# A change to a kernel

A Trainium2 kernel in raw Bass. Each change is traced through the code before it is run; then its result is given, and at the end why.

## The inputs

From the reference program:

~~~python
kernel_name = 'mk_decoder_preln_d2_seqx_r8_129f4d'
~~~

The reference program's inputs, by name, type and shape:

~~~text
x: float32 [8, 128, 256]
ctx_2048: float32 [8, 128, 256]
L0_attn_wq_sem: float32 [256, 1024]
L0_attn_wk_sem: float32 [256, 1024]
L0_attn_wq_geo: float32 [256, 1024]
L0_attn_wk_geo: float32 [256, 1024]
L0_attn_wv: float32 [256, 2048]
L0_attn_wo: float32 [2048, 256]
L0_attn_gate_logit: float32 [16]
L0_ffn_w1: float32 [1024, 256]
L0_ffn_w2: float32 [256, 1024]
L1_attn_Wq: float32 [2048, 256]
L1_attn_Wk: float32 [2048, 256]
L1_attn_Wv: float32 [2048, 256]
L1_attn_Wg: float32 [2048, 256]
L1_attn_Wo: float32 [256, 2048]
L1_attn_Ws1: float32 [16, 256]
L1_attn_Ws2: float32 [1024, 16]
L1_attn_bs2: float32 [1024]
L1_attn_g_norm_weight: float32 [128]
L1_ffn_wq_gate: int32 [704, 256]
L1_ffn_s_gate: float32 [704]
L1_ffn_wq_up: int32 [704, 256]
L1_ffn_s_up: float32 [704]
L1_ffn_wq_down: int32 [256, 704]
L1_ffn_s_down: float32 [256]
~~~

## The kernel

This version passes the check below. Parts that the changes do not touch are left out, as marked.

~~~python
import numpy as np
import concourse.bass as bass
from concourse import mybir
from contextlib import ExitStack
F32 = mybir.dt.float32
F32R = mybir.dt.float32r
BF16 = mybir.dt.bfloat16
I32 = mybir.dt.int32
ALU = mybir.AluOpType
ACT = mybir.ActivationFunctionType
AX = mybir.AxisListType
B, S, D = 8, 128, 256
# ... lines 13 to 31 left out
def hold(eng, sem, pair, per, off, k):
    value = after(pair, per, off, k)
    if isinstance(value, int) and value <= 0:
        return
    eng.wait_ge(sem, value)
# ... lines 37 to 109 left out
def decoder(nc, a, out):
    outer = ExitStack()
    with outer:
# ... lines 113 to 192 left out
        def semantic_attention(st):
# ... lines 194 to 247 left out
            with nc.Block() as block:
# ... lines 249 to 265 left out
                def _(pool):
# ... lines 267 to 270 left out
                    def step(p, c, proj, attn, tail, more):
# ... lines 272 to 274 left out
                        def times_sine(e):
                            hold(pool, halves_swapped, p, 2, c, e)
                            sw = by_batch(swapped[1][:, :])
                            pool.tensor_tensor(sw, sw, rope0[:, 2:3, :].to_broadcast([128, HB, S]), ALU.mult).then_inc(sine_done, 1)
# ... lines 279 to 292 left out
                        if proj:
                            times_sine(0)
# ... lines 295 to 298 left out
                        if proj:
                            times_sine(1)
# ... lines 301 to 311 left out
                def _(act):
# ... lines 313 to 325 left out
                    def step(p, c, proj, attn, tail, more):
# ... lines 327 to 353 left out
                        def swap_halves(e):
                            k = 2 * e + 1
                            hold(act, projected, p, 6, c, k)
                            hold(act, rotated, p, 4, c, k - 2)
                            if is_first(p, c) and e == 0:
                                act.wait_ge(cleared, 1)
                            bank, sw = proj_bank(c, k), swapped[1]
                            act.activation(sw[64:96, :], bank[96:128, :], ACT.Copy)
                            act.activation(sw[96:128, :], bank[64:96, :], ACT.Copy).then_inc(halves_swapped, 1)
# ... lines 363 to 365 left out
                        if proj:
                            swap_halves(0)
# ... lines 368 to 371 left out
                        if proj:
                            swap_halves(1)
# ... lines 374 to 399 left out
                def _(dve):
# ... lines 401 to 407 left out
                    def step(p, c, proj, attn, tail, more):
# ... lines 409 to 437 left out
                        def add_sine(k):
                            hold(dve, sine_done, p, 2, c, k // 2)
                            hold(dve, qk_read, p, 4, c, k)
                            dst = qk[c][k // 2][1]
                            dve.tensor_tensor(dst[64:128, :], dst[64:128, :], swapped[1][64:128, :], ALU.add).then_inc(rotated, 1)
# ... lines 443 to 456 left out
                        if proj:
                            rotate(1)
                            add_sine(1)
                        if tail:
# ... lines 461 to 463 left out
                        if tail:
                            residual(1)
                        if proj:
                            rotate(3)
                            add_sine(3)
# ... lines 469 to 476 left out
                def _(pe):
                    pe.wait_ge(const_in, 6 * 16)
                    norm.tensor(pe, 0, 0)
                    def step(p, c, proj, attn, tail, more):
                        h = 1 - c
                        def project_qk(k):
                            e, is_k = k // 2, k % 2
                            if c == 0 and k == 0:
                                pe.wait_ge(lo_done, p * 4 + 1)
                            if c == 0 and k == 2:
                                pe.wait_ge(lo_done, p * 4 + 3)
                            if isinstance(p, int) and p == 0 and k == 0:
                                pe.wait_ge(norm.lo_ready, 2 * c + 2)
                            if k < 2:
                                hold(pe, qk_read, p, 4, c - 1, 2 + k)
                            else:
                                hold(pe, v_evac, p, 2, c - 1, k - 2)
                            cols = slice(c * HN, (c + 1) * HN)
                            split_product(pe, proj_bank(c, k)[:, :],
                                          lambda kt: w4(w_hi)[:, kt, e, is_k, :], lambda kt: w4(w_lo)[:, kt, e, is_k, :],
                                          lambda kt: norm.hi[:, kt, cols], lambda kt: norm.lo[:, kt, cols]).then_inc(projected, 1)
# ... lines 498 to 549 left out
                        if proj:
                            project_qk(0)
                            project_qk(1)
# ... lines 553 to 565 left out
                        if tail:
                            project_out(0)
                        if proj:
                            project_qk(2)
                        if tail:
                            project_out(1)
                        if proj:
                            project_qk(3)
# ... lines 574 to 849 left out
        def slot_attention(st):
# ... lines 851 to 916 left out
            qz_evac = sem("a1_qz_evac")
            out_turned = sem("a1_out_turned")
            out_evac = sem("a1_out_evac")
            out_hi = sem("a1_out_hi")
            out_lo = sem("a1_out_lo")
            o_full = sem("a1_o_full")
            squared = sem("a1_squared")
            o_copied = sem("a1_o_copied")
            mean_done = sem("a1_mean")
            rms_done = sem("a1_rms")
            factored = sem("a1_factored")
            og_scaled = sem("a1_og_scaled")
            og_ready = [sem(f"a1_og{e}") for e in range(2)]
            summed = sem("a1_summed")
            added = sem("a1_added")
            with nc.Block() as block:
                @block.sync
                def _(sp):
                    with sp.Fori(1, PAIRS) as p:
                        sp.wait_ge(lo_done, p * 4)
                        sp.dma_start(w_raw[:, :], a["w1"][bass.ds(p, 1)].rearrange("o p n -> (o p) n")).then_inc(w_in, 16)
                    sp.wait_ge(lo_done, PAIRS * 4)
                    sp.dma_start(w_raw[:, 2048:2560], a["w1"][PAIRS][:, 2048:2560]).then_inc(w_in, 16)
                @block.gpsimd
                def _(pool):
                    norm.pool(pool, 3, 1)
                    def step(p, c, proj, attn, tail, more):
                        h = 1 - c
                        def split_low(i, ahead=0, count=None):
                            pool.wait_ge(hi_done, (p + ahead) * 4 + (i if count is None else count) + 1)
                            pool.tensor_tensor(part(w_lo, i), part(w_raw, i), part(w_hi, i).bitcast(F32), ALU.subtract).then_inc(lo_done, 1)
                        def scale_and_gate():
                            hold(pool, factored, p, 1, c - 2, 0)
                            pool.tensor_tensor(og[0][:, :, :], og[0][:, :, :], factor[:, 0, :].unsqueeze(2).to_broadcast([128, HB, 128]),
                                               ALU.mult).then_inc(og_scaled, 1)
                            hold(pool, gated, p, 4, c - 2, 3)
                            hold(pool, og_scaled, p, 1, c - 2, 0)
                            pool.tensor_tensor(og[0][:, :, :], og[0][:, :, :], gate[c][:, :, 0:128], ALU.mult).then_inc(og_ready[0], 1)
                        def output_low(e):
                            hold(pool, out_hi, p, 2, c - 2, e)
                            pool.tensor_tensor(ogT_lo[e][:, :], ogT[e][:, :], ogT_hi[e][:, :].bitcast(F32), ALU.subtract).then_inc(out_lo, 1)
                        def times_sine(k):
                            hold(pool, halves_swapped, p, 4, c, k)
                            sw = by_batch(swapped[k][:, :])
                            pool.tensor_tensor(sw, sw, rope1[:, 1:2, :].to_broadcast([128, HB, S]), ALU.mult).then_inc(sine_done, 1)
                        def weigh_slots():
                            hold(pool, ok_exp, p, 1, c - 1, 0)
                            hold(pool, qz_turned, p, 1, c - 2, 0)
                            pool.tensor_tensor(qz[:, :, :], ok[:, :, :], enz[h][:, :, :, :].rearrange("p b e m -> p (b e) m"),
                                               ALU.mult).then_inc(qz_ready, 1)
                        def rms_factor():
                            hold(pool, mean_done, p, 1, c - 1, 0)
                            pool.tensor_tensor(rms[:, :, :], mean_eps[:, :, :], norm.power[:, :].rearrange("p (e b) -> p e b", e=2),
                                               ALU.pow).then_inc(rms_done, 1)
                            hold(pool, rms_done, p, 1, c - 1, 0)
                            hold(pool, og_ready[1], p, 1, c - 2, 0)
                            pool.tensor_tensor(factor[:, :, :], rms[:, :, :], qinv[:, :, :].rearrange("p b e -> p e b"), ALU.mult).then_inc(factored, 1)
                        if tail and (proj or attn):
                            scale_and_gate()
                        if attn:
# ... lines 977 to 985 stand in the diff
                            if c == 1 and more:
                                split_low(S_QK0, 1)
                            times_sine(2)
                            times_sine(3)
                            if c == 1:
                                if more:
                                    split_low(S_QK1, 1)
                                split_low(S_OUT, 1, count=None if more else 0)
                        if tail and not proj and c == 0:
                            norm.pool(pool, 4, 0)
                        if attn:
                            rms_factor()
                    over_three(pool, PAIRS, step)
                @block.scalar
                def _(act):
                    norm.scalar(act, 1, 0)
                    act.wait_ge(gain_done, 1)
                    def copy_low_rank(c):
                        act.wait_ge(low_rank, c + 1)
                        if c:
                            act.wait_ge(s1_ready, c)
                        act.activation(s1_f[:, :], RANK[c][0:STACK, :], ACT.Identity,
                                       bias=one_rows[0:STACK, :]).then_inc(s1_evac, 1)
                        act.wait_ge(s1_evac, c + 1)
                        act.activation(s1T[:, c * HN:(c + 1) * HN], s1_f[:, :], ACT.Copy).then_inc(s1_hi, 1)
                    copy_low_rank(0)
                    def step(p, c, proj, attn, tail, more):
                        h = 1 - c
                        def split_high(i, ahead=0):
                            act.wait_ge(w_in, (p + ahead) * 16 + 16)
                            hold(act, projected, p, 8, 2 * ahead - 1, (1, 3, 4, 7)[i])
                            act.activation(part(w_hi, i), part(w_raw, i), ACT.Copy).then_inc(hi_done, 1)
                        def swap_halves(k):
                            hold(act, projected, p, 8, c, k)
                            hold(act, rotated, p, 4, c - 1, k)
                            bank, sw = PROJ[k % 3], swapped[k]
                            act.activation(sw[0:64, :], bank[64:128, :], ACT.Copy)
                            act.activation(sw[64:128, :], bank[0:64, :], ACT.Copy).then_inc(halves_swapped, 1)
                        def copy_vg(b):
                            hold(act, projected, p, 8, c, 4 + b)
                            hold(act, o_full, p, 2, c - 2, 1)
                            hold(act, gated, p, 4, c, b - 2)
                            act.activation(v[c][:, b, :], PROJ[(4 + b) % 3][:, 0:256], ACT.Copy)
                            act.activation(tanh[b % 2][:, :], PROJ[(4 + b) % 3][:, 256:512], ACT.Tanh, scale=0.5).then_inc(vg_evac, 1)
                        def exp_slots():
                            hold(act, clipped, p, 1, c, 0)
                            act.activation(esT[c][:, :], esT[c][:, :], ACT.Exp).then_inc(esT_ready, 1)
                        def copy_es():
                            hold(act, slots, p, 3, c, 1)
                            hold(act, ok_full, p, 1, c - 2, 0)
                            act.activation(es[c][:, :, :, :].rearrange("p b e m -> p (b e m)"), AUX[:, :], ACT.Copy).then_inc(es_copied, 1)
                            hold(act, slots, p, 3, c - 1, 2)
                            act.activation(es_hi[:, :], AUX[:, :], ACT.Copy).then_inc(es_copied, 1)
                        def exp_ok():
                            hold(act, ok_chain, p, 3, c - 1, 2)
                            act.activation(ok[:, :, :], ok[:, :, :], ACT.Exp).then_inc(ok_exp, 1)
                        def copy_qzT():
                            hold(act, qz_turned, p, 1, c - 1, 0)
                            hold(act, a_full, p, 4, c - 2, 3)
                            act.activation(qzT[:, :], MIX[:, :], ACT.Copy).then_inc(qz_evac, 1)
                        def copy_out(e):
                            hold(act, o_full, p, 2, c - 1, e)
                            hold(act, out_turned, p, 2, c - 2, e)
                            act.activation(og[e][:, :, :], by_batch(OO[:, :]), ACT.Copy).then_inc(o_copied, 1)
                            hold(act, q_inv, p, 2, c - 1, 1)
                            hold(act, mean_done, p, 1, c - 2, 0)
                            hold(act, o_copied, p, 2, c - 1, e)
                            for b in range(HB):
                                last = act.activation(OO[:, b * 128:(b + 1) * 128], OO[:, b * 128:(b + 1) * 128], ACT.Square,
                                                      scale=qinv[:, b, e:e + 1], accum_out=ssum[:, e, b:b + 1])
                            last.then_inc(squared, 1)
                        def copy_ogT(e):
                            hold(act, out_turned, p, 2, c - 2, e)
                            act.activation(ogT[e][:, :], MIX[:, :], ACT.Copy, scale=gain_half[:, :]).then_inc(out_evac, 1)
                        def output_high(e):
                            hold(act, out_evac, p, 2, c - 2, e)
                            act.activation(ogT_hi[e][:, :], ogT[e][:, :], ACT.Copy).then_inc(out_hi, 1)
                        if proj:
                            exp_slots()
                            swap_halves(0)
                        if attn:
# ... lines 1067 to 1082 stand in the diff
                            if c == 1 and more:
                                split_high(S_QK0, 1)
                            if is_first(p, c):
                                norm.scalar(act, 1, 1)
                                copy_low_rank(1)
                            swap_halves(2)
                            swap_halves(3)
                            if c == 1 and more:
                                split_high(S_QK1, 1)
                            copy_vg(0)
                        if attn:
                            copy_out(0)
                        if proj and c == 1:
                            split_high(S_OUT, 1)
                        if proj:
                            copy_vg(1)
                            copy_vg(2)
                        if attn:
                            copy_out(1)
                        if proj:
                            copy_vg(3)
                    over_three(act, PAIRS, step)
                @block.vector
                def _(dve):
                    norm.vector_stats(dve, 3, 1)
                    norm.vector_low(dve, 1, 0)
                    norm.vector_apply(dve, 3, 1)
                    def low_rank_low(c):
                        dve.wait_ge(s1_hi, c + 1)
                        low, cols = slice(2 * GROUP, STACK), slice(c * HN, (c + 1) * HN)
                        dve.tensor_tensor(s1T[low, cols], s1_f[low, :], s1T[low, cols].bitcast(F32), ALU.subtract).then_inc(s1_ready, 1)
                    low_rank_low(0)
                    def pick_weights(pair):
                        dve.tensor_copy(ws2_pair[:, :], ws2[:, bass.ds(pair * 128, 128)]).then_inc(picked, 1)
                    dve.wait_ge(ws2_done, 1)
                    pick_weights(0)
                    def step(p, c, proj, attn, tail, more):
                        h = 1 - c
                        def times_cosine(k):
                            hold(dve, halves_swapped, p, 4, c, k)
                            hold(dve, a_full, p, 4, c - 2, k // 2)
                            dve.tensor_tensor(by_batch(qk[c][k // 2][k % 2][:, :]), by_batch(PROJ[k % 3][:, :]),
                                              rope1[:, 0:1, :].to_broadcast([128, HB, S]), ALU.mult).then_inc(qk_read, 1)
                        def add_sine(k):
                            hold(dve, sine_done, p, 4, c, k)
                            hold(dve, qk_read, p, 4, c, k)
                            dst = qk[c][k // 2][k % 2]
                            dve.tensor_tensor(dst[:, :], dst[:, :], swapped[k][:, :], ALU.add).then_inc(rotated, 1)
                        keep = mask_t[:, :].unsqueeze(1).to_broadcast([128, HB, 128])
                        def causal_scores(e):
                            hold(dve, a_full, p, 4, c, e)
                            hold(dve, ok_full, p, 1, c - 1, 0)
                            dve.scalar_tensor_tensor(out=by_batch(aT[e][:, :]), in0=by_batch(AA[e][:, :]), scalar=128.0 ** -0.5,
                                                     in1=keep, op0=ALU.mult, op1=ALU.mult).then_inc(a_evac, 1)
                        def causal_weights(e):
                            hold(dve, a_full, p, 4, c - 1, 2 + e)
                            hold(dve, o_full, p, 2, c - 2, e)
                            dve.tensor_tensor(by_batch(w2T[e][:, :]), by_batch(AA[e][:, :]), keep, ALU.mult).then_inc(a_evac, 1)
# ... lines 1141 to 1150 left out
                                              ALU.subtract).then_inc(es_low, 1)
                        def invert_sum():
                            hold(dve, slots, p, 3, c, 2)
                            hold(dve, qz_ready, p, 1, c - 2, 0)
                            dve.reciprocal(enz[c][:, :, :, :].rearrange("p b e m -> p (b e m)"), AUX[:, :]).then_inc(enz_ready, 1)
                        def shift_ok():
                            hold(dve, ok_full, p, 1, c - 1, 0)
                            hold(dve, qz_ready, p, 1, c - 2, 0)
                            dve.tensor_tensor(ok[:, :, :], groups(MIX[:, :]), enz[h][:, :, :, :].rearrange("p b e m -> p (b e) m"),
                                              ALU.mult).then_inc(ok_chain, 1)
                            hold(dve, ok_chain, p, 3, c - 1, 0)
                            dve.tensor_reduce(okmax[:, :], ok[:, :, :], AX.X, ALU.max).then_inc(ok_chain, 1)
                            hold(dve, ok_chain, p, 3, c - 1, 1)
                            dve.tensor_tensor(ok[:, :, :], ok[:, :, :], okmax[:, :].unsqueeze(2).to_broadcast([128, 2 * HB, M]),
                                              ALU.subtract).then_inc(ok_chain, 1)
                        def sum_slots():
                            hold(dve, ok_exp, p, 1, c - 1, 0)
                            dve.tensor_reduce(qsum[:, :], ok[:, :, :], AX.X, ALU.add).then_inc(q_inv, 1)
                            hold(dve, q_inv, p, 2, c - 1, 0)
                            hold(dve, squared, p, 2, c - 2, 1)
                            hold(dve, factored, p, 1, c - 2, 0)
                            dve.reciprocal(qinv[:, :, :].rearrange("p b e -> p (b e)"), qsum[:, :]).then_inc(q_inv, 1)
                        def silu(b):
                            hold(dve, vg_evac, p, 4, c, b)
                            for e in range(2):
                                hold(dve, og_ready[e], p, 1, c - 2, 0)
                            dve.scalar_tensor_tensor(out=gate[c][:, b, :], in0=tanh[b % 2][:, :], scalar=1.0,
                                                     in1=PROJ[(4 + b) % 3][:, 256:512], op0=ALU.add, op1=ALU.mult).then_inc(gated, 1)
                        def scale_and_gate(e):
                            hold(dve, factored, p, 1, c - 2, 0)
                            hold(dve, gated, p, 4, c - 2, 3)
                            for b in range(HB):
                                last = dve.scalar_tensor_tensor(out=og[e][:, b, :], in0=og[e][:, b, :], scalar=factor[:, e, b:b + 1],
                                                                in1=gate[c][:, b, e * 128:(e + 1) * 128], op0=ALU.mult, op1=ALU.mult)
                            last.then_inc(og_ready[e], 1)
                        def mean():
                            hold(dve, squared, p, 2, c - 1, 1)
                            hold(dve, rms_done, p, 1, c - 2, 0)
                            dve.tensor_scalar(mean_eps[:, :, :], ssum[:, :, :], 1.0 / 128, EPS, ALU.mult, ALU.add).then_inc(mean_done, 1)
                        def residual(j):
                            hold(dve, summed, p, 2, c - 2, j)
                            xs = x[:, HB * c + 2 * j:HB * c + 2 * j + 2, :]
                            dve.tensor_tensor(xs, xs, OO[:, :].rearrange("p (b n) -> p b n", b=2), ALU.add).then_inc(added, 1)
                        if tail and not attn:
                            hold(dve, out_turned, p, 2, c - 3, 1)
                            scale_and_gate(0)
                            scale_and_gate(1)
                        if proj:
                            clip()
                        if attn:
                            shift_ok()
                        if tail and attn:
                            scale_and_gate(1)
                        if proj:
                            low_es()
                            times_cosine(0)
                            if is_first(p, c):
                                norm.vector_low(dve, 1, 1)
# ... lines 1209 to 1226 stand in the diff
                            add_sine(1)
                        if attn and not proj:
                            hold(dve, added, p, 2, c - 2, 1)
                            norm.vector_stats(dve, 4, 0)
                            mean()
                            norm.vector_apply(dve, 4, 0)
                        if proj:
                            times_cosine(3)
                            add_sine(2)
                            add_sine(3)
                            silu(0)
                            silu(1)
                            silu(2)
                        if proj:
                            causal_scores(0)
                            causal_scores(1)
                        if attn and proj:
                            mean()
                        if proj:
                            silu(3)
                    over_three(dve, PAIRS, step)
                @block.tensor
                def _(pe):
                    norm.tensor(pe, 3, 0)
                    def slot_rank(c):
                        pe.wait_ge(norm.lo_ready, HB + 2 * c + 2)
                        if c == 0:
                            pe.wait_ge(ws1_lo_done, 1)
                        cols = slice(c * HN, (c + 1) * HN)
                        split_product(pe, RANK[c][0:STACK, :], lambda kt: ws1_hi[:, kt, :], lambda kt: ws1_lo[:, kt, :],
                                      lambda kt: norm.hi[:, kt, cols], lambda kt: norm.lo[:, kt, cols]).then_inc(low_rank, 1)
                    slot_rank(0)
                    def step(p, c, proj, attn, tail, more):
                        h = 1 - c
                        def project_qk(k):
                            e, is_k = k // 2, k % 2
                            if c == 0 and k == 0:
                                pe.wait_ge(lo_done, p * 4 + 1)
                            if c == 0 and k == 2:
                                pe.wait_ge(lo_done, p * 4 + 2)
                            if k < 2:
                                hold(pe, gated, p, 4, c - 1, 2 + k)
                            elif k == 2:
                                hold(pe, gated, p, 4, c - 1, 1)
                            else:
                                hold(pe, qk_read, p, 4, c, 0)
                            cols = slice(c * HN, (c + 1) * HN)
                            split_product(pe, PROJ[k % 3][:, :],
                                          lambda kt: w4(w_hi)[:, kt, e, is_k, :], lambda kt: w4(w_lo)[:, kt, e, is_k, :],
                                          lambda kt: norm.hi[:, kt, cols], lambda kt: norm.lo[:, kt, cols]).then_inc(projected, 1)
                        def project_vg(b):
                            if c == 0 and b == 0:
                                pe.wait_ge(lo_done, p * 4 + 4)
                            if b < 3:
                                hold(pe, qk_read, p, 4, c, 1 + b)
                            else:
                                hold(pe, gated, p, 4, c, 0)
                            t0 = (c * HB + b) * S
                            split_product(pe, PROJ[(4 + b) % 3][:, :],
                                          lambda kt: norm.hi[:, kt, t0:t0 + S], lambda kt: norm.lo[:, kt, t0:t0 + S],
                                          lambda kt: wvg(w_hi)[:, kt, :], lambda kt: wvg(w_lo)[:, kt, :]).then_inc(projected, 1)
                        def slot_scores():
                            hold(pe, enz_ready, p, 1, c - 1, 0)
                            if isinstance(p, int) and p == 0:
                                pe.wait_ge(s1_ready, c + 1)
                            if c == 0:
                                pe.wait_ge(picked, p + 1)
                            pe.matmul(AUX[:, :], ws2_pair[:, :], s1T[:, c * HN:(c + 1) * HN],
                                      start=True, stop=True).then_inc(slots, 1)
                        def turn_slots():
                            hold(pe, esT_ready, p, 1, c, 0)
                            for b in range(HB):
                                cols = slice(b * S, (b + 1) * S)
                                last = pe.transpose(AUX[:, cols], esT[c][:, cols], ident[:, :])
                            last.then_inc(slots, 1)
                        def running_sum():
                            hold(pe, es_low, p, 1, c, 0)
                            pe.matmul(AUX[:, :], mask_r[:, :], es_hi[:, :], start=True, stop=False)
                            pe.matmul(AUX[:, :], mask_r[:, :], es_lo[:, :], start=False, stop=True).then_inc(slots, 1)
                        def scores(e):
                            hold(pe, rotated, p, 4, c, 2 * e + 1)
                            hold(pe, a_evac, p, 4, c - 1, 2 + e)
                            for b in range(HB):
                                cols = slice(b * S, (b + 1) * S)
                                last = pe.matmul(AA[e][:, cols], qk[c][e][1][:, cols], qk[c][e][0][:, cols], start=True, stop=True)
                            last.then_inc(a_full, 1)
# ... lines 1313 to 1318 stand in the diff
                                    at = (b * 2 + e) * M
                                    last = pe.matmul(MIX[:, at:at + M], aT[e][:, b * S:(b + 1) * S], es[h][:, b, e, :], start=True, stop=True)
# ... lines 1321 to 1327 stand in the diff
                        def out_of_slots(e):
                            hold(pe, qz_evac, p, 1, c - 1, 0)
                            hold(pe, esT_ready, p, 1, c - 1, 0)
                            hold(pe, a_evac, p, 4, c - 1, e)
                            rows = slice(e * M, (e + 1) * M)
                            for b in range(HB):
                                cols = slice(b * S, (b + 1) * S)
                                last = pe.matmul(AA[e][:, cols], esT[h][rows, cols], qzT[rows, cols], start=True, stop=True)
                            last.then_inc(a_full, 1)
                        def mix(e):
                            hold(pe, a_evac, p, 4, c - 1, 2 + e)
                            hold(pe, vg_evac, p, 4, c - 1, 3)
                            if e == 0:
                                hold(pe, added, p, 2, c - 2, 1)
                            else:
                                hold(pe, squared, p, 2, c - 1, 0)
                            for b in range(HB):
                                last = pe.matmul(OO[:, b * 128:(b + 1) * 128], w2T[e][:, b * S:(b + 1) * S],
                                                 v[h][:, b, e * 128:(e + 1) * 128], start=True, stop=True)
                            last.then_inc(o_full, 1)
# ... lines 1348 to 1356 stand in the diff
                                last = pe.transpose(MIX[:, b * S:(b + 1) * S], og[e][:, b, :], ident[:, :])
                            last.then_inc(out_turned, 1)
                        def project_out(j):
                            hold(pe, out_lo, p, 2, c - 2, 1)
                            if c == 0 and j == 0:
                                pe.wait_ge(lo_done, p * 4 + (3 if proj else 1))
                            if j:
                                hold(pe, added, p, 2, c - 2, 0)
                            else:
                                hold(pe, squared, p, 2, c - 2, 1)
                            for b in range(2):
                                t0 = (2 * j + b) * S
                                passes = [(o, w, e) for e in range(2) for o, w in ((ogT_hi, w_hi), (ogT_hi, w_lo), (ogT_lo, w_hi))]
                                for i, (o, w, e) in enumerate(passes):
                                    last = pe.matmul(OO[:, b * 256:(b + 1) * 256], o[e][:, t0:t0 + S], wo(w)[:, e, :],
                                                     start=(i == 0), stop=(i == len(passes) - 1))
                            last.then_inc(summed, 1)
                        if proj:
                            slot_scores()
                        if attn:
                            into_slots()
                        if proj:
                            project_qk(0)
                            turn_slots()
                            project_qk(1)
                        if is_first(p, c):
                            norm.tensor(pe, 3, 1)
                        if tail:
                            turn_out(0)
                        if proj:
# ... lines 1387 to 1414 stand in the diff
                        if proj:
                            scores(0)
                            scores(1)
                            project_vg(3)
                    over_three(pe, PAIRS, step)
        def causal_cross(st):
            sb = tensors(st, "x1_")
            HD = D // H
            GH = 4
            GROUPS = H // GH
            head_rows = sb("head_rows", [128, 8])
            qT_all = sb("qT_all", [128, KT, N])
            qT = [sb(f"qT{i}", [128, KT, S]) for i in range(2)]
            keys = [[sb(f"keys{i}{kt}", [128, 8, S]) for kt in range(KT)] for i in range(2)]
            values = [sb(f"values{i}", [128, H, HD + 1]) for i in range(2)]
            probs = [sb(f"probs{i}", [128, GH, S]) for i in range(GROUPS)]
            gmax = [sb(f"gmax{i}", [128, GH]) for i in range(2)]
            probsT = [sb(f"probsT{i}", [128, GH * S]) for i in range(2)]
            inv = sb("inv", [128, H])
            mixed_n = sb("mixed_n", [128, H, HD])
            QT, SC, PT, OO = banks[4:8], banks[0:4], banks[4:6], banks[6:8]
            rows_in = sem("x1_head_rows_in")
            ones_set = sem("x1_ones_set")
            q_evac = sem("x1_q_evac")
            q_ready = sem("x1_q")
            keys_ready = sem("x1_keys")
            values_ready = sem("x1_values")
            scored = sem("x1_scored")
            maxed = sem("x1_maxed")
            shifted = sem("x1_shifted")
            exped = sem("x1_exped")
            turned = sem("x1_turned")
            turn_evac = sem("x1_turn_evac")
            part_mixed = sem("x1_mixed")
            finish_chain = sem("x1_finish")
            MATRICES = (((0, 1), "gate"), ((B // 2 - 1, 1), "up"))
            def before(o, g, lag):
                return o + (g - lag) // GROUPS, (g - lag) % GROUPS
            def finishes(p, c):
                return not is_first(p, c)
            def lagging(p, c, unit, lag, begin):
                o, g = before(c, unit, lag)
                if (o < c or begin) and (o == c or finishes(p, c)):
                    yield o, g
            def over_batches(eng, step):
                step(0, 0, True)
                step(0, 1, True)
                with eng.Fori(1, B // 2 - 1) as p:
                    step(p, 0, True)
                    step(p, 1, True)
                step(B // 2 - 1, 0, True)
                step(B // 2 - 1, 1, True)
                step(B // 2, 0, False)
            with nc.Block() as block:
                @block.sync
                def _(sp):
                    sp.dma_start(head_rows[:, :], a["head_rows"]).then_inc(rows_in, 16)
                    sp.dma_start(kept["gate_int"][:, :, :], a["ffn1_gate"]).then_inc(ffn1_in, 16)
# ... lines 1473 to 1778 left out
~~~

## The check

Each version is built for the chip and then run in the instruction-level simulator with its race detector on. The run must end, and the outputs must be finite and agree with the reference within bounds. A version can fail by a data race, a semaphore race, a deadlock, NaN or inf, wrong values, a read of memory that it has not written, or a refusal by the build. The simulator fills memory that was never written with NaN and refuses most reads of bytes that still belong to an earlier tile.

## Change 1, to the kernel above

~~~diff
--- before.py
+++ after.py
@@ -977,9 +977,11 @@
                             weigh_slots()
                         if tail:
                             output_low(0)
+                        if proj:
+                            times_sine(0)
+                        if tail:
                             output_low(1)
                         if proj:
-                            times_sine(0)
                             if c == 0:
                                 split_low(S_VG)
                             times_sine(1)
@@ -1067,16 +1069,14 @@
                             exp_ok()
                         if proj:
                             copy_es()
+                            output_high(0)
+                        if attn:
+                            copy_qzT()
+                        if proj:
+                            swap_halves(1)
                         if tail:
-                            copy_ogT(0)
-                        if tail:
-                            output_high(0)
                             copy_ogT(1)
                             output_high(1)
-                        if proj:
-                            swap_halves(1)
-                        if attn:
-                            copy_qzT()
                         if proj:
                             if c == 0 and not is_first(p, c):
                                 split_high(S_VG)
@@ -1209,18 +1209,17 @@
                                 low_rank_low(1)
                             invert_sum()
                             times_cosine(1)
+                        if attn:
+                            causal_weights(0)
+                            causal_weights(1)
+                        if proj:
+                            add_sine(0)
                         if tail:
                             residual(0)
-                        if attn:
-                            causal_weights(0)
-                        if proj:
-                            add_sine(0)
-                        if attn:
-                            causal_weights(1)
+                        if proj:
+                            times_cosine(2)
                         if tail:
                             residual(1)
-                        if proj:
-                            times_cosine(2)
                         if attn:
                             sum_slots()
                         if proj:
@@ -1313,6 +1312,7 @@
                         def into_slots():
                             hold(pe, a_evac, p, 4, c - 1, 1)
                             hold(pe, qz_evac, p, 1, c - 2, 0)
+                            hold(pe, out_evac, p, 2, c - 3, 1)
                             hold(pe, enz_ready, p, 1, c - 1, 0)
                             for b in range(HB):
                                 for e in range(2):
@@ -1321,7 +1321,7 @@
                             last.then_inc(ok_full, 1)
                         def turn_weights():
                             hold(pe, qz_ready, p, 1, c - 1, 0)
-                            hold(pe, out_evac, p, 2, c - 2, 1)
+                            hold(pe, out_evac, p, 2, c - 2, 0)
                             for b in range(HB):
                                 last = pe.transpose(MIX[:, b * S:(b + 1) * S], qz[:, 2 * b:2 * b + 2, :].rearrange("p e m -> p (e m)"), ident[:, :])
                             last.then_inc(qz_turned, 1)
@@ -1348,9 +1348,12 @@
                         def turn_out(e):
                             hold(pe, og_ready[e], p, 1, c - 2, 0)
                             if e:
-                                hold(pe, out_evac, p, 2, c - 2, 0)
+                                if attn:
+                                    hold(pe, qz_evac, p, 1, c - 1, 0)
+                                else:
+                                    hold(pe, out_evac, p, 2, c - 2, 0)
                             else:
-                                hold(pe, qz_evac, p, 1, c - 2, 0)
+                                hold(pe, out_evac, p, 2, c - 3, 1)
                                 if attn:
                                     hold(pe, ok_chain, p, 3, c - 1, 0)
                             for b in range(HB):
@@ -1387,28 +1390,27 @@
                             project_qk(2)
                         if is_first(p, c):
                             slot_rank(1)
+                        if attn:
+                            turn_weights()
+                        if proj:
+                            running_sum()
+                            project_qk(3)
                         if tail:
                             turn_out(1)
-                        if proj:
-                            running_sum()
-                        if attn:
-                            turn_weights()
-                        if proj:
-                            project_qk(3)
                         if attn:
                             out_of_slots(0)
+                            out_of_slots(1)
                         if tail:
                             project_out(0)
-                        if attn:
-                            out_of_slots(1)
+                        if proj:
+                            project_vg(0)
                         if tail:
                             project_out(1)
                         if proj:
-                            project_vg(0)
+                            project_vg(1)
                         if attn:
                             mix(0)
                         if proj:
-                            project_vg(1)
                             project_vg(2)
                         if attn:
                             mix(1)
~~~

### Trace

**Step 1. Hunks in order.**
- Pool: `times_sine(0)` moves between `output_low(0)` and `output_low(1)`. Buffers: `swapped[0]`, `ogT_lo`. Semaphores: `sine_done`, `out_lo`.
- Scalar: `copy_ogT(0)` is deleted. `output_high(0)` moves from `if tail` to `if proj`, after `copy_es()`. `copy_qzT()` and `swap_halves(1)` move ahead of `copy_ogT(1)`. Buffers: `ogT`, `ogT_hi`, `qzT`, MIX. Semaphores: `out_evac`, `out_hi`, `qz_evac`, `halves_swapped`.
- Vector: both `causal_weights` calls go ahead of `add_sine(0)` and `residual(0)`, and `times_cosine(2)` goes ahead of `residual(1)`. Touched: AA, `w2T`, OO, `qk`.
- Tensor, `into_slots`: a new hold on `out_evac` (c - 3, 1), guarding MIX.
- Tensor, `turn_weights`: its hold on `out_evac` falls from index 1 to index 0.
- Tensor, `turn_out`: the holds follow the MIX order out 0, weights, out 1.
- Tensor, step order: `turn_weights`, `running_sum`, `project_qk(3)`, `turn_out(1)`, then both `out_of_slots`, with `project_out` and `project_vg` interleaved.

**Step 2. Value of a hold.** The body of `after` is left out. The printed uses fit (2·pair + off)·per + k + 1: `hold(pe, rotated, p, 4, c, 2 * e + 1)` counts four increments per step. `hold` returns without a wait where that is an integer at or below zero. `over_three` is left out too, but offsets c - 1 for attn and c - 2 for tail put proj at global step 0, attn from step 1 and tail from step 2.

**Step 3. Pool hunk.** `times_sine(0)` waits for `halves_swapped` k = 0, and ACT issues `swap_halves(0)` near the start of its step. It writes only `swapped[0]`. `output_low(0)` in front of it waits `hold(pool, out_hi, p, 2, c - 2, e)`, so it depends on the ACT hunk. The move itself asks for nothing that comes later; whether `out_hi` counts correctly is taken up below.

**Step 4. Scalar hunk: who now writes `ogT[0]`?** The only writer is `copy_ogT(e)`: `act.activation(ogT[e][:, :], MIX[:, :], ACT.Copy, scale=gain_half[:, :]).then_inc(out_evac, 1)`. After the change the ACT step calls, in order, `exp_slots`, `swap_halves(0)`, `exp_ok`, `copy_es`, `output_high(0)`, `copy_qzT`, `swap_halves(1)`, `copy_ogT(1)`, `output_high(1)`, and then the unchanged printed rest. No call `copy_ogT(0)` remains. So `out_evac` can rise only by one per tail step, at `copy_ogT(1)`, while every hold still counts two per step.

**Step 5. Steps 0 and 1 on ACT.** With p = 0, c = 0, `output_high(0)` now runs because proj is true. Its hold is (0 - 2)·2 + 1 = -3, so there is no wait. It reads `ogT[0]` with no writer in this block, writes `ogT_hi[0]` and raises `out_hi` to 1. With p = 0, c = 1 the hold is (-1)·2 + 1 = -1, again none, and `out_hi` becomes 2. Are those bytes unwritten? The allocation and any initial fill fall in lines 851 to 916, which are left out, and the SBUF space may carry bytes from an earlier phase. A read of unwritten memory is therefore possible here, but the printed lines do not settle it.

**Step 6. Does step 1 still move?** PE runs `into_slots`, `project_qk(0)`, `turn_slots`, `project_qk(1)`, `project_qk(2)`, `turn_weights`. Its `out_evac` hold is (1 - 2)·2 + 0 + 1 = -1, no wait. Its `qz_ready` comes from Pool's `weigh_slots`, which needs `ok_exp`; ACT issues `exp_ok` before `copy_qzT`. `copy_qzT` then gets `qz_turned`, and `swap_halves(1)` follows. `project_qk(2)` depends on `gated` of the step before, not on that swap. Nothing in this new order blocks step 1.

**Step 7. Step 2 on ACT (p = 1, c = 0).** `output_high(0)` executes `hold(act, out_evac, p, 2, c - 2, e)`: (2 - 2)·2 + 0 + 1 = 1. No `copy_ogT` has run, so `out_evac` is 0. The next possible increment is `copy_ogT(1)`, later on the same ACT queue. The PSUM page of the Trainium skill describes the ScalarE queue as strict FIFO, so that increment cannot pass the waiting instruction. ACT waits on its own later instruction for ever.

**Step 8. Could another engine meet the wait?** `out_evac` is incremented in `copy_ogT` alone among the printed lines. PE is stuck by the same count: `turn_weights` at step 2 needs `out_evac` >= 1, and `turn_out(1)`, which `copy_ogT(1)` needs through `hold(act, out_turned, p, 2, c - 2, e)`, value 2, stands behind it on PE. So even without the ACT cycle, a second cycle runs PE, ACT, PE. The stall does not depend on timing.

**Step 9. MIX holds, taken as written.** The intended order is `into_slots`, `turn_out(0)`, `turn_weights`, `turn_out(1)`. `turn_out(0)` waits for `ok_chain` 0, the DVE read of MIX. `turn_weights` waits for the evacuation of out 0, and `turn_out(1)` for `qz_evac` of c - 1. The next `into_slots` waits for `out_evac` (c - 3, 1), which is out 1 of the previous step. The chain is closed for two increments per step; it is the missing first increment that breaks it.

**Step 10. Vector and remaining tensor order.** `causal_weights(0)` needs `a_full` index 2 from `out_of_slots(0)`. PE reaches that after `project_qk(3)`, whose `qk_read` index 0 comes from the earlier `times_cosine(0)`. `project_vg(0)` needs `qk_read` index 1, also earlier on DVE. `project_vg(1)` needs `times_cosine(2)`, behind `residual(0)`, which needs only `project_out(0)`. `mix(0)` needs `added` index 1 from `residual(1)`, and `project_out(1)` precedes it. No further cycle shows.

**Step 11. Weighing.** The certain fault is the hang at global step 2: ACT waits for `out_evac` >= 1 at `output_high(0)`, with its only producer behind it. The early read of `ogT[0]` comes sooner in time, but whether it is refused rests on unseen allocation lines. Wrong values from a missing `ogT[0]` cannot be reached, since the run should not end. The forecast is a deadlock, with an uninitialised read as the main alternative.

Verdict before the run: it deadlocks (chance of passing: 2 in 100).

### Result

The version read memory that it had not written, or went out of bounds.

~~~text
RuntimeError: Attempt to read data for sbuf tensor a1_ogT0 (id: 153) accessed memory that's uninitialized
~~~

## Trying a fix

Steps 4 and 5 found this: `a1_ogT0` is `ogT[0]`, read by `output_high(0)` under `proj` at global step 0, with `copy_ogT(0)` deleted. A repair needs that writer back under `tail`, before `output_high(0)` and before `copy_qzT()`, as the new MIX order requires.

~~~diff
--- before.py
+++ after.py
@@ -1070,4 +1070,6 @@
                         if proj:
                             copy_es()
+                        if tail:
+                            copy_ogT(0)
                             output_high(0)
                         if attn:
~~~

`ogT[0]` is written before each read, and `out_evac` and `out_hi` rise twice per tail step again. MIX then runs slots, out 0, weights, out 1 without a cycle. `project_out(1)` now follows `project_vg(0)`, so `projected` index 4 no longer protects the output weights, but `copy_out(0)` waits for `mix(0)` before `split_high(S_OUT, 1)`. Left-out lines and the first loop pass, where the c - 3 hold counts 0, remain the risk. Chance of passing: 88 in 100.

The patched version passed the check.

The run confirms that the unwritten read is gone and that no hang follows; the patched version was not run on a chip. The patch cures the fault and keeps every move except that of `output_high(0)` to `proj`. The `tail` guard on `output_high(0)` removes the read at step 0, and the restored `copy_ogT(0)` removes the hang of step 7; the writer alone, with the read still under `proj`, would have left the read at step 0. The placing at step 0 rests on left-out lines, as does the first loop pass. `split_high` could name `projected` index 5, since `project_out(1)` now follows `project_vg(0)`; `copy_out(0)` covers it today.

## Why change 1 failed

The deciding rule comes from `hold` and from the check: a target at or below zero orders nothing, and a read needs an earlier write. `copy_es()`, in front of the read, needs only `slots` >= 2, which `slot_scores` and `turn_slots` supply, so nothing stops ACT before it.

Before the change, `copy_ogT(0)` and `output_high(0)` both stood under `if tail`, the writer first.

A chip would be harmed too. Past the stale read, ACT would stop in the hang of step 7, which was not run.

The trace in hindsight. Step 5 found the exact read, with the right values -3 and -1, then set it aside: "the SBUF space may carry bytes from an earlier phase". That assumed inherited bytes might count as written, with no line in support. Whether lines 851 to 916 fill `ogT[0]` was indeed not printed; the message shows that its bytes were unwritten. The printed code pointed the other way: the one remaining call of `copy_ogT` sits under `if tail` and writes `ogT[1]`, and for this read the check refuses both unwritten memory and bytes of an earlier tile.

Step 11 then ranked the hang first as "certain", although step 5 had put the read at step 0 and step 7 put the hang at step 2. A version refused at step 0 never reaches step 2.

The arithmetic of steps 7 and 8 holds. That hang is a real second fault, which the failing run never reached. The patched version lacks it, since the restored call supplies the missing increment.

To carry over. When a consumer in a software pipeline moves to an earlier stage's guard or loses its producer call, evaluate its hold at the first step. A target at or below zero orders nothing, so unless an initial fill or another wait covers the read, it can come before any write, and that failure can come ahead of a later hang from the missing increment.
